# A change to a kernel

A Trainium2 kernel in raw Bass. Each change is traced through the code before it is run; then its result is given, and at the end why.

## The inputs

From the reference program:

~~~python
kernel_name = 'mk_lm_tower_d1_tok_ids512_r4_9efc51'
~~~

The reference program's inputs, by name, type and shape:

~~~text
x: int32 [32, 128]
itok_BS_0_21: int32 [32, 128]
L0_tok_W_embed: float32 [22, 128]
L0_tok_W_proj: float32 [128, 128]
L0_tok_b_proj: float32 [128]
L0_tok_W_gap: float32 [256]
L0_tok_b_gap: float32 [1]
L0_attn_Wq: float32 [8, 16]
L0_attn_Wk: float32 [8, 16]
L0_attn_Wv: float32 [8, 16, 16]
L0_attn_Wm: float32 [128, 128]
L0_ffn_Wg: float32 [128, 8]
L0_ffn_W: float32 [8, 128, 512]
L0_ffn_V: float32 [8, 128, 512]
L0_ffn_W2: float32 [8, 512, 128]
~~~

## The kernel

This version passes the check below. Parts that the changes do not touch are left out, as marked.

~~~python
import concourse.bass as bass
from concourse import mybir
from contextlib import ExitStack
def tower(nc, tok_x, tok_y, we_t, w_proj, b_proj, w_gap, b_gap, iota66, wqk_pl, wv_bd, w_m, w_g, w_up, v_up, w_down,
          eye, below, head_mask, row_consts, rank8, region0, out):
    f32 = mybir.dt.float32
    i32 = mybir.dt.int32
    ALU = mybir.AluOpType
    ACT = mybir.ActivationFunctionType
    AX = mybir.AxisListType
    NB, T, E = 32, 128, 128
    NV = we_t.shape[1]
    H = T // 2
    ROWS = 26
    BLKS = 5
    STEPS = ROWS * BLKS
    SKEW = 2
# ... lines 18 to 20 left out
    RT = BLKS * PITCH
    RING = 3 * ROWS
# ... lines 23 to 29 left out
    with ctx:
        def sb(name, shape, dt=f32):
            return ctx.enter_context(nc.sbuf_tensor(name, shape, dt))
        def pb(name, shape, dt=f32):
            return ctx.enter_context(nc.psum_tensor(name, shape, dt))
        def sem(name):
            return ctx.enter_context(nc.semaphore(name))
        th_dram = nc.dram_tensor("th_dram", (2, NB, T, T), f32).ap()
        g_dram = nc.dram_tensor("g_dram", (2, NB, T, T), f32).ap()
        x_dram = nc.dram_tensor("x_dram", (2, NB, T, T), f32).ap()
# ... lines 40 to 43 left out
        NQ = NB // 4
        TILES = 2 * NB * T // 128 + NX - 1
        HALF = NB // 2
        EARLY = 2 * HALF * T // 128 - NX + 1
# ... lines 48 to 82 left out
        run = sb("run", [128, NQ + 1, NX])
# ... lines 84 to 91 left out
        D = al("D", [128, 6 * H + 2 * RT * (H + 1) + (STEPS + RING + 3 * ROWS) * H])
        at, parts = 0, []
        for shape in ((2, 2, H), (2, H), (RT, H + 1), (RT, H + 1), (STEPS, H), (RING, H), (ROWS, 3, H)):
# ... lines 95 to 97 left out
            part = D[:, at:at + size]
            at += size
            parts.append(part.rearrange("p (a b c) -> p a b c", b=shape[1], c=shape[2]) if len(shape) == 3
                         else part.rearrange("p (a c) -> p a c", c=shape[1]))
        U, V, M, X, TH, N, C3 = parts
        free = D[:, at - (RING + 3 * ROWS) * H:at]
        tokx = TH[0:V3, SKEW:SKEW + NB * T // H, :].rearrange("p a c -> p (a c)").bitcast(i32)
# ... lines 105 to 107 left out
        ye = al("ye", [128, H + 2], i32)
        te = al("te", [128, H + 2])
# ... lines 110 to 120 left out
        gm = al("gm", [NV, NV])
        gpart = al("gpart", [NV, 3, NV], bf16)
        gleft = al("gleft", [NV, 2, NV])
        uv = al("uv", [NV, 2])
        cnt = al("cnt", [NV, 2, 4, NB])
        thr = al("thr", [T, NB, T])
        align.close()
        wup_hi, wup_lo, vup_hi, vup_lo = (
            sb(n, [128, NX, F], fr) for n in ("wup_hi", "wup_lo", "vup_hi", "vup_lo"))
        wdn = sb("wdn", [128, NX, FC, E])
        def parts_of(c):
            kind, e = c // NX, c % NX
            staged = stage[c % 2][:]
# ... lines 134 to 140 stand in the diff
        x1 = [sb(f"x1{k}", [T, 4, T]) for k in range(2)]
        xn = [sb(f"xn{k}", [T, 4, T]) for k in range(2)]
        xnt = [sb(f"xnt{k}", [128, 512]) for k in range(2)]
        rden = sb("rden", [128, T])
        heads_sb = sb("heads_sb", [128, 4, T])
        ybuf = sb("ybuf", [T, YR, T])
        ont = [sb(f"ont{k}", [128, 5 * T]) for k in range(2)]
        x3t = sb("x3t", [128, 512])
        sq = [sb(f"sq{k}", [128, 1024]) for k in range(3)]
        pt = [sb(f"pt{k}", [128, 1024]) for k in range(2)]
        qk_hi = sb("qk_hi", [128, 128], fr)
        qk_x = sb("qk_x", [128, 128])
        qk_k = sb("qk_k", [128, 128])
# ... lines 154 to 170 left out
        first = sb("first", [128, 4])
# ... lines 172 to 174 left out
        slot = sb("slot", [128, NQ, 2, 4], i32)
        tilesf = sb("tilesf", [128, TILES])
        tilf = sb("tilf", [128, 2, TILES])
        past = sb("past", [128, TILES, NX])
        ones8 = sb("ones8", [128, NX])
        xrow = [stage[k // 2][:, ROW * (k % 2):ROW * (k % 2) + ROW] for k in range(4)]
        yrow = [ybuf[:, k, :] for k in range(YR)]
        xcol_hi = [sb(f"xcol_hi{k}", [128, T], fr)[:, :] for k in range(2)]
        xcol_lo = [sb(f"xcol_lo{k}", [128, T], fr)[:, :] for k in range(2)]
        act_up = [sq[0][:, F * k:F * k + F] for k in range(2)]
        hid = [sq[1][:, F * k:F * k + F] for k in range(2)]
        hidt = xnt
        dest = sb("dest", [128, YR], i32)
        rowgate = sb("rowgate", [128, YR])
        ya = [sq[q // 2][:, 512 * (q % 2):512 * (q % 2) + 512].rearrange("p (b j) -> p b j", j=T)
# ... lines 190 to 196 stand in the diff
        s_cnt = sem("s_cnt")
        s_small = sem("s_small")
        s_smallv = sem("s_smallv")
        s_gyp = sem("s_gyp")
        s_gy = sem("s_gy")
        s_thp = sem("s_thp")
        s_thf = sem("s_thf")
        s_thr = sem("s_thr")
        s_th = [sem(f"s_th{c}") for c in range(BLKS)]
        s_gap = sem("s_gap")
        s_edge = sem("s_edge")
        s_init = sem("s_init")
# ... lines 209 to 212 left out
        s_lin = sem("s_lin")
# ... lines 214 to 216 left out
        s_lst = [sem(f"s_lst{c}") for c in range(BLKS)]
# ... lines 218 to 221 left out
        s_e2 = sem("s_e2")
        s_out = sem("s_out")
        s_ohy = sem("s_ohy")
        s_tokx = sem("s_tokx")
        s_thw = [sem(f"s_thw{c}") for c in range(BLKS)]
        s_qkh = sem("s_qkh")
        s_stage = [sem(f"s_stage{k}") for k in range(2)]
        s_whi = sem("s_whi")
        s_wlo = sem("s_wlo")
        s_wd = sem("s_wd")
        s_wraw = sem("s_wraw")
        s_sent = sem("s_sent")
        s_rkc = sem("s_rkc")
        s_xcl = sem("s_xcl")
        s_const = sem("s_const")
        s_consts = sem("s_consts")
        s_ldq = sem("s_ldq")
        s_half = sem("s_half")
        s_h0 = sem("s_h0")
        s_ldx = sem("s_ldx")
        s_dv = sem("s_dv")
        s_xn = sem("s_xn")
        s_var = sem("s_var")
        s_lnv = sem("s_lnv")
        s_root = sem("s_root")
        s_hs = sem("s_hs")
        s_hx = sem("s_hx")
        s_xntp = sem("s_xntp")
        s_xnt = sem("s_xnt")
        s_va = sem("s_va")
        s_qkp = sem("s_qkp")
        s_qk = sem("s_qk")
# ... lines 254 to 271 left out
        s_x3t = sem("s_x3t")
# ... lines 273 to 295 left out
        s_yl = [sem(f"s_yl{q}") for q in range(NQ)]
# ... lines 297 to 299 left out
        def need(eng, s, n):
            if n > 0:
                eng.wait_ge(s, n)
        def shifted(t, row, rows, second):
            a = t[:, row:row + rows, 0:H]
            return bass.AP(tensor=a.tensor, offset=a.offset, ap=[a.ap[0], [H + 1, rows], [1, second], [1, H]])
        def cells(t, s, lo, hi):
            return t[:, s, lo:hi]
        def span(c, h):
            lo, hi = max(c * ROWS, SKEW * h), min((c + 1) * ROWS, T + SKEW * h)
            return lo, hi
        def lane_rows(t, d, h, lo, hi):
            lo, hi = lo - SKEW * h, hi - SKEW * h
            a = t[d, :, lo:hi, :] if d == 0 else t[d, :, T - hi:T - lo, :][:, ::-1, :]
            return a[:, :, H * h:H * h + H]
        def slot_of(i, r):
            return i * PITCH + r
        def above(k):
            return ps[:, 7, H * (k % 2):H * (k % 2) + H]
        def weights_of(s):
            bank = 1 + s % 6
            return ps[:, bank, 0:3 * H].rearrange("p (a c) -> p a c", c=H)
# ... lines 322 to 329 left out
        for i in range(BLKS):
# ... lines 331 to 333 left out
            for e in range(ROWS + LAG):
                edges += 1
                of_m, of_x = edge_rows(e)
                if of_m:
                    m_edge[i, of_m + SKEW] = edges
                if of_x:
                    x_edge[i, of_x + SKEW] = edges
# ... lines 341 to 344 left out
        def quad(piece, n, ahead):
            if (n + ahead) % 4 == 0 and 0 <= n + ahead < NB:
                piece((n + ahead) // 4)
        def late(piece, n, ahead, by):
            q = (n + ahead) // 4
            if (n + ahead) % 4 == 0 and 0 <= q < NQ - 3:
                piece(q)
            q = (n + ahead + by) // 4
            if (n + ahead + by) % 4 == 0 and NQ - 3 <= q < NQ:
                piece(q)
        def pta(n):
            return n + (n + 1) // 2
        def ptd(n):
            return n // 2
        def at_tile(k):
            return slice(k, k + 1) if isinstance(k, int) else bass.ds(k, 1)
        def round_of(k, c):
            return 16 * (k // 4 + 1) if isinstance(k, int) else (k - c) * 4 + 16
        def sent_rows(k, w):
            return 16 * (k // YR + 1) if isinstance(k, int) else k - w + 16
        def over(a, n):
# ... lines 366 to 371 stand in the diff
                                                < min(span(BLKS - 1, h)[1], (BLKS - 1) * ROWS + b)
                                                for a, b in zip(LAST, LAST[1:]) for h in range(2))]
        @block.sync
        def _(sp):
            sp.dma_start(toky[:], tok_y.partition_broadcast(NV)).then_inc(s_tok, 16)
            sp.dma_start(tokx[:], tok_x.partition_broadcast(V3)).then_inc(s_tokx, 16)
            sp.wait_ge(s_thf, NQ)
            sp.wait_ge(s_thr, NQ)
            for c in range(BLKS):
                lo, hi = c * ROWS, min((c + 1) * ROWS, T)
                sp.dma_start(th_dram[0][:, lo:hi, :].rearrange("b i j -> i b j"), thf[lo:hi, :, :]).then_inc(s_thw[c], 16)
                sp.dma_start(th_dram[1][:, T - hi:T - lo, :].rearrange("b i j -> i b j"),
                             thr[T - hi:T - lo, :, :]).then_inc(s_thw[c], 16)
                sp.wait_ge(s_thw[c], 32)
                sp.wait_ge(s_cnt, 2)
                for h in range(2):
                    lo, hi = span(c, h)
                    for d in range(2):
# ... lines 390 to 423 stand in the diff
                sp.dma_start(xf[:], x_dram[0, b].rearrange("b i j -> i b j")).then_inc(s_ldx, 16)
                sp.dma_start(xb[:], x_dram[1, b].rearrange("b i j -> i b j")).then_inc(s_ldx, 16)
            def load_weights(c):
                kind, e = c // NX, c % NX
                need(sp, s_whi, c - 1)
                need(sp, s_wlo, c - 1)
                sp.dma_start(stage[c % 2][:], (w_up, v_up)[kind][e]).then_inc(s_stage[c % 2], 16)
# ... lines 431 to 438 stand in the diff
                    load_down(n - CHUNKS)
            sp.wait_ge(s_pad0, 2)
            sp.dma_start(xd_dram[NX * REG:NX * REG + 128, :], padt[:]).then_inc(s_padw, 16)
            sp.wait_ge(s_whi, CHUNKS)
            sp.wait_ge(s_wlo, CHUNKS)
            def pad(e):
                sp.wait_ge(s_counts, 1)
                row = sp.value_load(tili[0:1, 2, e:e + 1], min_val=0, max_val=NX * REG)
                sp.dma_start(xd_dram[bass.ds(row, 128), :], padt[:]).then_inc(s_padw, 16)
            def rows_sent(quads, tables):
                for k in range(8):
                    sp.wait_ge(s_sc[k], 16 * quads)
# ... lines 451 to 459 left out
            for k in range(UNROLLED):
                if k == EARLY:
                    rows_sent(NQ, 2)
# ... lines 463 to 473 left out
            for q in range(NQ):
                b = slice(4 * q, 4 * q + 4)
# ... lines 476 to 478 left out
            for q in range(NQ):
                b = slice(4 * q, 4 * q + 4)
                sp.wait_ge(s_fin, 2 * q + 2)
                sp.dma_start(out[b].rearrange("b i j -> i b j"), h1[:, b, :]).then_inc(s_out, 16)
            sp.wait_ge(s_out, 16 * NQ)
        @block.tensor
        def _(pe):
            def three(dst, a, b, first=True, last=True):
                nc.tensor.matmul(dst, a[0], b[0], start=first, stop=False)
# ... lines 488 to 496 left out
            for q in range(NQ):
# ... lines 498 to 500 left out
            for q in range(NQ):
# ... lines 502 to 506 left out
                m.then_inc(s_thp, 1)
            pe.wait_ge(s_cnt, 3)
            pe.wait_ge(s_thf, 1)
            pe.wait_ge(s_thr, 1)
            pe.wait_ge(s_const, 16 * 10)
            pe.wait_ge(s_thf, 2)
            pe.wait_ge(s_thr, 2)
            nc.tensor.matmul(ps[:, 1, 0:E], raw_v[:], raw_m[:], start=True, stop=True)
            nc.tensor.matmul(ps[:, 0, 0:1], cnt[:, 0].rearrange("p r b -> p (r b)"), uv[:, 0:1], start=True, stop=False)
            nc.tensor.matmul(ps[:, 0, 0:1], cnt[:, 1].rearrange("p r b -> p (r b)"), uv[:, 1:2],
                             start=False, stop=True).then_inc(s_small, 1)
            pe.wait_ge(s_zd, 1)
            pe.wait_ge(s_gap, 1)
# ... lines 520 to 526 stand in the diff
            def project(q):
# ... lines 528 to 533 stand in the diff
                m.then_inc(s_qkp, 1)
            def distances(n):
                q, k = n // 4, n % 4
                g = slice(32 * k, 32 * k + 32)
                pe.wait_ge(s_kx, q + 1)
                need(pe, s_sq, n)
                for c in range(2):
                    m = nc.tensor.matmul(ps[:, 3 + c, :], qs[q % 2][g, :], kx[q % 2][g, 512 * c:512 * c + 512],
                                         start=True, stop=True)
                m.then_inc(s_d, 1)
            def turn_and_attend(n):
                turned = n - 1
                q, k = turned // 4, turned % 4
# ... lines 547 to 563 left out
                if n > 0:
                    for h in [*range(0, NH, 2), *range(1, NH, 2)]:
                        bank, at = (1, 0) if k == 3 else (7, T + T * k)
                        nc.tensor.matmul(ps[16 * (h - h % 2):16 * (h - h % 2) + 32, bank, at:at + T],
# ... lines 568 to 572 left out
                                             start=False, stop=(k == 3 and h % 2 == 1))
                    m.then_inc(s_o, 1)
            def spread(q):
                pe.wait_ge(s_rden, q + 1)
                pe.wait_ge(s_num, 2 * q + 2)
                for k in range(4):
                    m = nc.tensor.matmul(ps[:, 1, T * k:T * k + T], heads_sb[:, k, :], rden[:], start=True, stop=True)
                m.then_inc(s_bc, 1)
            def merge(q):
                pe.wait_ge(s_on, q + 1)
                for k in range(4):
                    c = slice(T * k, T * k + T)
                    m = nc.tensor.matmul(ps[:, 1, c], ont[q % 2][:, T + T * k:2 * T + T * k], wm_sb[:], start=True, stop=True)
# ... lines 586 to 599 stand in the diff
                    m = nc.tensor.matmul(ps[:, 2, 256 + NX * k:256 + NX * k + NX], x3t[:, T * k:T * k + T], wg_sb[:],
                                         start=True, stop=True)
                m.then_inc(s_lgp, 1)
            def ranks(q):
                pe.wait_ge(s_msk, q + 1)
                nc.tensor.matmul(ps[:, 2, 320:320 + NX * 5], below_sb[:], msk[:, :, :].rearrange("p b e -> p (b e)"),
                                 start=True, stop=False)
                for j in range(4):
                    of_batch = msk[:, j, :]
                    m = nc.tensor.matmul(ps[:, 2, 320 + NX * (j + 1):320 + NX * 5], ones_sb[:],
                                         bass.AP(tensor=of_batch.tensor, offset=of_batch.offset,
                                                 ap=[of_batch.ap[0], [0, 4 - j], of_batch.ap[1]]), start=False, stop=(j == 3))
                m.then_inc(s_rkp, 1)
# ... lines 613 to 618 left out
            def up(k, c, e):
                pe.wait_ge(s_xc, k + 1)
                pe.wait_ge(s_xcl, k + 1)
                for n, hi, lo, free in ((3, wup_hi, wup_lo, s_silu), (4, vup_hi, vup_lo, s_hid)):
                    if not (isinstance(k, int) and k < 1):
                        pe.wait_ge(free, k)
                    m = three(ps[:, n, :], (xcol_hi[c % 2], xcol_lo[c % 2]),
                              [w[:, bass.ds(e, 1), :].rearrange("p e f -> p (e f)") for w in (hi, lo)])
# ... lines 627 to 644 left out
            def experts_begin():
# ... lines 646 to 650 left out
                pe.wait_ge(s_num, 2 * NQ)
# ... lines 652 to 654 left out
            def pe_tiles(first, count):
                places = range(count)
                expert = {0: expert_of(first)}
                for n in places:
                    k, c = first + n, n % 4
# ... lines 660 to 667 left out
                    if n + 1 < count and (not isinstance(k, int) or k + 1 < TILES):
                        expert[n + 1] = expert_of(k + 1)
                    if not isinstance(k, int) or k >= 2:
                        down(k - 2, (c + 2) % 4, expert[n - 2])
            pe.wait_ge(s_const, 16 * 10)
            pe.wait_ge(s_consts, 6)
            pe.wait_ge(s_wraw, 1)
            for n in STEPS_OF_ATTENTION:
                pair(distances, n, 2)
                if 0 <= n <= NB:
                    turn_and_attend(n)
                k = n - START
                if k >= 0:
# ... lines 681 to 692 stand in the diff
                if k >= 1:
                    turn(k - 1, (k + 3) % 4)
                if k >= 2:
                    down(k - 2, (k + 2) % 4, expert.pop(k - 2))
                late(ranks, n, -15, 1)
            pe.wait_ge(s_table, 2)
            with pe.Fori(UNROLLED, ROUNDS_END, 8) as t:
                pe_tiles(t, 8)
            pe_tiles(ROUNDS_END, TILES - ROUNDS_END + 2)
        @block.scalar
        def _(act):
            for dst, src in ((wet_sb[:], we_t), (wproj_sb[:], w_proj), (bproj_sb[:], b_proj),
                             (wgap_sb[:], w_gap), (bgap_sb[:], b_gap), (iota_sb[:], iota66)):
# ... lines 706 to 732 left out
            def to_right_half(i, e):
                of_m, of_x = edge_rows(e)
                if of_m is not None:
                    act.wait_ge(s_row, i * ROWS + of_m)
                    m, m_to = M[0:64, slot_of(i, of_m), H:H + 1], M[64:128, slot_of(i, of_m + SKEW), 0:1]
                if of_x is not None:
                    act.wait_ge(s_lin, i * ROWS + of_x)
                    x, x_to = X[0:64, slot_of(i, of_x), H:H + 1], X[64:128, slot_of(i, of_x + SKEW), 0:1]
                if of_m is not None and of_x is not None:
                    edge(beside(m_to, x_to), beside(m, x))
                elif of_m is not None:
                    edge(m_to, m)
                else:
                    edge(x_to, x)
            for i in range(BLKS):
                if i > 0:
                    act.wait_ge(s_ren, 4 * i)
                    first = slot_of(i, 0)
                    edge(beside(M[64:128, first + SKEW, 0:1], X[64:128, first + SKEW, 0:1]),
                         beside(M[0:64, first, H:H + 1], X[0:64, first, H:H + 1]))
                for e in range(ROWS + LAG):
# ... lines 754 to 759 stand in the diff
                act.wait_ge(s_var, k)
                nc.scalar.activation(lnv[:, c, 0:n, :], var[:, c, 0:n, :], ACT.Ln).then_inc(s_lnv, 1)
                act.wait_ge(s_lnv, k)
                nc.scalar.activation(r1[:, c, 0:n, :], lnv[:, c, 0:n, :], ACT.Exp, scale=-0.5).then_inc(s_root, 1)
            rounds = [0]
            def posterior(q):
                act.wait_ge(s_e2, q + 1)
                nc.scalar.activation(h0q[q % 2][:], h0q[q % 2][:], ACT.Exp).then_inc(s_half, 1)
            def root_first(q):
                rounds[0] += 1
                root(rounds[0], 0, 2)
            def root_second(q):
# ... lines 772 to 775 left out
            def tokens_high(q):
                act.wait_ge(s_xntp, q + 1)
                need(act, s_qkp, q - 1)
                nc.scalar.activation(xnt[q % 2][:], ps[:, 0, :], ACT.Copy).then_inc(s_xnt, 1)
# ... lines 780 to 788 left out
            def qk_high(q):
                act.wait_ge(s_qkp, q + 1)
                need(act, s_qk, q)
                nc.scalar.activation(qk_hi[:], ps[:, 2, 0:T], ACT.Copy).then_inc(s_qkh, 1)
# ... lines 793 to 814 left out
            def inputs(q):
                act.wait_ge(s_x3tp, q + 1)
                need(act, s_lgp, q)
                nc.scalar.activation(x3t[:], ps[:, 0, :], ACT.Copy).then_inc(s_x3t, 1)
            def gates(q):
                act.wait_ge(s_df, q + 1)
                if q < NQ - 3:
# ... lines 822 to 833 left out
                nc.scalar.activation(act_up[c % 2], ps[:, 3, :], ACT.Silu).then_inc(s_silu, 1)
            def hidden_turned(k, c):
                act.wait_ge(s_htp, k + 1)
                if not (isinstance(k, int) and k < 2):
                    act.wait_ge(s_dn, k - 1)
                nc.scalar.activation(hidt[c % 2][:], ps[:, 5, :], ACT.Copy).then_inc(s_ht, 1)
            def act_tile(k, c, head=False, tail=0):
                if tail < 2:
                    silu(k, c)
                if tail < 1:
                    columns(k + 1, (c + 1) % 4)
                if not (head and k < 1) and tail < 3:
# ... lines 846 to 860 stand in the diff
                    columns(0, 0)
                k = n - START
                if 0 <= k < UNROLLED:
                    act_tile(k, k % 4, head=True)
            with act.Fori(UNROLLED, ROUNDS_END, 4) as t:
                for c in range(4):
                    act_tile(t + c, c)
            for k in range(ROUNDS_END, TILES + 1):
                act_tile(k, k % 4, tail=max(0, k - TILES + 2))
        @block.gpsimd
        def _(pool):
            pool.memset(padt[:], 0.0).then_inc(s_pad0, 1)
# ... lines 873 to 877 left out
            pool.memset(M[:, :, 0:1], NEG)
            pool.memset(X[:, :, 0:1], X0)
            pool.memset(X[:, 0, 1:H + 1], X0)
# ... lines 881 to 885 left out
            pool.memset(M[0:64, 0, 1:H + 1], NEG)
            pool.memset(M[0:64, 0, 0:1], 0.0)
            pool.memset(TH[0:64, T:STEPS, :], 0.0).then_inc(s_init, 1)
            pool.wait_ge(s_init, 2)
            pool.memset(M[64:128, 0, 1:H + 1], 0.0)
            pool.memset(TH[64:128, 0, :], 0.0)
            pool.memset(TH[64:128, 1, :], -NEG).then_inc(s_init, 1)
            for i in range(BLKS):
                for k in range(ROWS):
                    s, at = i * ROWS + k, slot_of(i, k)
                    n = N[:, s % RING, :]
                    pool.wait_ge(s_add, i * ADDS + k + 1)
                    pool.tensor_tensor(C3[:, k, 0:2, :], shifted(M, at, 1, 2),
                                       bass.AP(tensor=n.tensor, offset=n.offset,
                                               ap=[n.ap[0], [H, 1], [0, 2], [1, H]]),
                                       ALU.subtract).then_inc(s_diff, 1)
                    pool.tensor_tensor(C3[:, k, 2, :], M[:, at + 1, 0:H], n, ALU.subtract).then_inc(s_diff, 1)
            for c in range(BLKS):
                pool.wait_ge(s_lst[c], stored[c])
# ... lines 905 to 920 left out
            def inputs_normed(q):
                pool.wait_ge(s_hs, q + 1)
                for k in range(4):
                    m = pool.tensor_scalar(h1[:, 4 * q + k, :], h0q[q % 2][:, k, :], hs[:, q % 2, 0, k:k + 1],
                                           hs[:, q % 2, 1, k:k + 1], ALU.mult, ALU.add)
                m.then_inc(s_hx, 1)
            def weights(c):
                hi, lo, staged = parts_of(c)
                pool.wait_ge(s_stage[c % 2], 16 * (c // 2 + 1))
                pool.tensor_copy(hi, staged).then_inc(s_whi, 1)
                pool.wait_ge(s_whi, c + 1)
                pool.tensor_tensor(lo, staged, hi.bitcast(f32), ALU.subtract).then_inc(s_wlo, 1)
            def keys_of_heads(q):
                pool.wait_ge(s_qk, q + 1)
# ... lines 935 to 938 left out
                pool.wait_ge(s_x3, q + 1)
                pool.tensor_copy(pay[q % 3][:, :, 1, 0:E], pay[q % 3][:, :, 0, 0:E]).then_inc(s_x3c, 1)
            def sent(q):
                if q + 3 >= NQ:
                    return
                for k in range(8):
                    pool.wait_ge(s_sc[k], 16 * q + 16)
                pool.engine_nop().then_inc(s_sent, 1)
            def scatter(k, w):
                pool.wait_ge(s_dest, k + 1)
                pool.wait_ge(s_y, k + 1)
                pool.nop(nofuse=True)
# ... lines 951 to 960 stand in the diff
                    weights(n + 1)
                if n >= SCATTERS_FROM:
                    scatter(n - SCATTERS_FROM, (n - SCATTERS_FROM) % YR)
            for k in range(START + UNROLLED - SCATTERS_FROM, UNROLLED):
                scatter(k, k % YR)
            with pool.Fori(UNROLLED, YROUNDS_END, YR) as t:
                for j in range(YR):
                    scatter(t + j, (UNROLLED + j) % YR)
            for k in range(YROUNDS_END, TILES):
                scatter(k, k % YR)
        @block.vector
        def _(dve):
# ... lines 973 to 994 left out
            V_.reduce_sum(cnt[:, 1, 0, :], ohy[:, :].rearrange("p (b i) -> p b i", i=T), AX.X).then_inc(s_cnt, 1)
# ... lines 996 to 1000 left out
            V_.reduce_sum(cnt[:, 0, 0, :], ohx[0:NV, :].rearrange("p (b i) -> p b i", i=T), AX.X).then_inc(s_cnt, 1)
# ... lines 1002 to 1014 left out
            def row(t, s):
                return cells(t, s, 1, H + 1)
            for i in range(BLKS):
                def best_from_above(k):
                    at = slot_of(i, k)
# ... lines 1020 to 1022 left out
                    nc.vector.scalar_tensor_tensor(above(k), cells(M, at, 0, H), n2a[:, 0:1], row(M, at),
                                                   ALU.add, ALU.max).then_inc(s_above, 1)
                def weigh(k):
                    at = slot_of(i, k)
                    need(dve, s_lin, i * ROWS + k)
# ... lines 1028 to 1030 left out
                    x = shifted(X, at, 1, 2)
                    x = bass.AP(tensor=x.tensor, offset=x.offset, ap=[x.ap[0], x.ap[2], x.ap[3]])
                    nc.vector.tensor_tensor(U[:, k % 2], x, weights_of(i * ROWS + k)[:, 0:2, :], ALU.mult).then_inc(s_weigh, 1)
                def best_of_row(k):
                    s, at = i * ROWS + k, slot_of(i, k + 1)
# ... lines 1036 to 1040 left out
                    nc.vector.tensor_tensor_scan(row(M, at), above(k), TH[:, s, :], cells(M, at, 0, 1),
                                                 ALU.max, ALU.subtract).then_inc(s_row, 1)
                def sums(of_n, of_v):
                    if of_n is not None:
                        s = i * ROWS + of_n
                        dve.wait_ge(s_row, s + 1)
                        if of_n == 0 and i > 2:
                            dve.wait_ge(s_lst[i - 3], stored[i - 3])
                        m, th, n = row(M, slot_of(i, of_n + 1)), TH[:, s, :], N[:, s % RING, :]
# ... lines 1050 to 1058 left out
                def sum_of_row(k):
                    at = slot_of(i, k + 1)
# ... lines 1061 to 1063 left out
                    nc.vector.tensor_tensor_scan(row(X, at), weights_of(i * ROWS + k)[:, 2, :], V[:, k % 2, :], cells(X, at, 0, 1),
                                                 ALU.mult, ALU.add).then_inc(s_lin, 1)
# ... lines 1066 to 1076 left out
                if i < BLKS - 1:
                    def from_row(t, r):
                        a = t[:, slot_of(i, ROWS) + r, :]
                        return bass.AP(tensor=a.tensor, offset=a.offset, ap=[a.ap[0], [1, H + 2]])
                    dve.wait_ge(s_lin, (i + 1) * ROWS)
                    dve.wait_ge(s_edge, x_edge[i, ROWS + 1])
                    nc.vector.tensor_scalar(ye[:], from_row(X, 0).bitcast(i32), EXPONENT, None,
# ... lines 1084 to 1086 left out
                    nc.vector.tensor_scalar(from_row(X, 2).bitcast(i32), from_row(X, 0).bitcast(i32), MANTISSA, X0_BITS,
                                            ALU.bitwise_and, ALU.bitwise_or).then_inc(s_ren, 1)
                    dve.wait_ge(s_ren, 4 * i + 2)
                    nc.vector.tensor_tensor(from_row(M, 2), from_row(M, 0), te[:], ALU.add).then_inc(s_ren, 1)
            z = slot_of(BLKS - 1, ROWS)
            ends = slice(64, 96)
            dve.wait_ge(s_lin, STEPS)
            V_.tensor_scalar(xz[ends, :].bitcast(i32), X[ends, z, H:H + 1].bitcast(i32), MANTISSA, X0_BITS,
                             ALU.bitwise_and, ALU.bitwise_or).then_inc(s_zm, 1)
            V_.tensor_scalar(yz[ends, :], X[ends, z, H:H + 1].bitcast(i32), EXPONENT, None,
                             ALU.bitwise_and).then_inc(s_zm, 1)
            dve.wait_ge(s_zm, 2)
            link(V_.tensor_scalar(tz[ends, :], yz[ends, :], -float(X0_BITS), LN2 / ONE, ALU.add, ALU.mult))
            link(V_.scalar_tensor_tensor(mz[ends, :], tz[ends, :], n2a[ends, 0:1], M[ends, z, H:H + 1], ALU.add, ALU.add))
            dve.wait_ge(s_zl, 1)
            total = lz[ends, 0:1]
            V_.scalar_tensor_tensor(zdiag[ends, :],
                                    bass.AP(tensor=total.tensor, offset=total.offset, ap=[total.ap[0], [0, NB]]),
                                    mz[ends, 0:1], eye_sb[ends, ends], ALU.add, ALU.mult).then_inc(s_zd, 1)
            dve.wait_ge(s_zp, 1)
            link(V_.tensor_scalar(nvt[:], ps[:, 0, 0:NB], -1.0, LNX0, ALU.mult, ALU.add))
            def log_posterior(q):
                h = h0q[q % 2]
# ... lines 1110 to 1116 stand in the diff
                dve.wait_ge(s_ldx, 32 * (q + 1))
                link(V_.scalar_tensor_tensor(xf[:], xf[:], 1.0 / X0, xb[:, :, ::-1], ALU.mult, ALU.mult))
                dve.wait_ge(s_half, q + 1)
                V_.tensor_tensor(h[:], xf[:], h[:], ALU.mult).then_inc(s_h0, 1)
            def moments(c, src):
                for k in range(4):
                    m = V_.bn_stats(st6[:, k, :], src(k))
                link(m)
                for k in range(4):
                    m = V_.bn_aggr(mv[:, c, k, :], st6[:, k, :])
                link(m)
                m = V_.tensor_scalar(var[:, c, 0, :], mv[:, c, :, 1], EPS, None, ALU.add)
                if c == 0:
# ... lines 1130 to 1140 left out
            def first_moments(q):
                dve.wait_ge(s_h0, q + 1)
                moments(0, lambda k: h0q[q % 2][:, k, :])
            def first_norms(q):
                h = h0q[q % 2]
# ... lines 1146 to 1155 left out
            def queries_keys(q):
                dve.wait_ge(s_qkh, q + 1)
# ... lines 1158 to 1162 left out
                V_.tensor_scalar(qk_k[:], qk_x[:], rowc_sb[:, 3:4], rowc_sb[:, 4:5], ALU.mult, ALU.add).then_inc(s_qk, 1)
            def nearest(n):
                dve.wait_ge(s_sq, n + 1)
                need(dve, s_p, n - 2)
                V_.tensor_reduce(mn[:, n % 3, :], sq[n % 3][:].rearrange("p (h s) -> p h s", s=T), AX.X, ALU.min).then_inc(s_mn, 1)
# ... lines 1168 to 1179 left out
            def residual(q):
                dve.wait_ge(s_rp, q + 1)
                dve.wait_ge(s_hx, q + 1)
                b = slice(4 * q, 4 * q + 4)
# ... lines 1184 to 1195 left out
            def pick(src, k):
                link(V_.tensor_reduce(top[:, k, :], src, AX.X, ALU.max))
                link(V_.tensor_tensor(eq[:], src, over(top[:, k, :], NX), ALU.is_equal))
                link(V_.tensor_tensor(eq[:], eq[:], each(rank8_sb[:], 4), ALU.mult))
                link(V_.tensor_reduce(first[:], eq[:], AX.X, ALU.max))
                link(V_.tensor_tensor(ohk[:, k], each(rank8_sb[:], 4), over(first[:], NX), ALU.is_equal))
            def logits():
                return ps[:, 2, 256:288].rearrange("p (b e) -> p b e", e=NX)
            def choose_first(q):
                dve.wait_ge(s_lgp, q + 1)
                pick(logits(), 0)
            def choose_second(q):
                link(V_.scalar_tensor_tensor(lg2[:], ohk[:, 0], -1e30, logits(), ALU.mult, ALU.add))
                pick(lg2[:], 1)
                V_.tensor_tensor(msk[:, 0:4, :], ohk[:, 0], ohk[:, 1], ALU.add).then_inc(s_msk, 1)
# ... lines 1211 to 1217 stand in the diff
            def places(q):
                dve.wait_ge(s_rkc, q + 1)
                both = ohk[:, :, :, :].rearrange("p j b e -> p j (b e)")
                link(V_.tensor_tensor(both, both, each(rank[:].rearrange("p b e -> p (b e)"), 2), ALU.mult))
                link(V_.tensor_reduce(slotf[:], ohk[:], AX.X, ALU.add))
                V_.tensor_copy(slot[:, q], slotf[:]).then_inc(s_slot, 1)
            def gate_weights(q):
                V_.tensor_copy(pay[q % 3][:, :, :, E:E + 1].rearrange("p b j o -> p b (j o)"), tokf[:, 4 * q:4 * q + 4, :])
                weights = [pay[q % 3][:, :, j, E + 1:ROW].rearrange("p b o -> p (b o)") for j in range(2)]
                dve.wait_ge(s_ex, q + 1)
                if q < NQ - 3:
                    link(V_.tensor_scalar(gate[:, 0, :], gate[:, 1, :], 1.0, None, ALU.add))
# ... lines 1230 to 1235 left out
            def tile_experts(first, count):
                at = slice(0, count)
                link(V_.tensor_tensor_scan(ends, ones8[:], tiles, 0.0, ALU.mult, ALU.add))
                link(V_.tensor_tensor(past[:, at, :], over(tilesf[:, at], NX), each(ends, count), ALU.is_ge))
                link(V_.tensor_reduce(tilf[:, 0, at], past[:, at, 0:NX - 1], AX.X, ALU.add))
                V_.tensor_copy(tili[:, 1, first:first + count], tilf[:, 0, at])
            def tile_jumps(gap, count):
                at = slice(0, count)
                link(V_.tensor_tensor(past[:, at, :], past[:, at, :], each(gap, count), ALU.mult))
                link(V_.tensor_reduce(tilf[:, 1, at], past[:, at, :], AX.X, ALU.add))
            def early_counts():
                V_.memset(ones8[:], 1.0)
                V_.tensor_copy(tilesf[:], tili[:, 3, 0:TILES])
                dve.wait_ge(s_rkc, NQ // 2)
                link(V_.tensor_tensor(counts, run[:, NQ // 2, :], region_sb[:], ALU.subtract))
# ... lines 1251 to 1254 left out
            def early_tiles():
                tile_experts(0, EARLY)
                tile_jumps(jump, EARLY)
                at = slice(0, EARLY)
                link(V_.tensor_tensor(tilf[:, 1, at], tilf[:, 1, at], tilesf[:, at], ALU.add))
                V_.tensor_scalar(tili[:, 0, at], tilf[:, 1, at], 128.0, None, ALU.mult).then_inc(s_table, 1)
# ... lines 1261 to 1264 left out
            def all_counts():
                dve.wait_ge(s_rkc, NQ)
                V_.tensor_copy(tili[:, 2, 0:NX], run[:, NQ, :]).then_inc(s_counts, 1)
                link(V_.tensor_tensor(counts, run[:, NQ, :], region_sb[:], ALU.subtract))
# ... lines 1269 to 1278 left out
            def other_rows():
                tile_jumps(jump, TILES - EARLY)
                at = slice(0, TILES - EARLY)
                link(V_.scalar_tensor_tensor(tilf[:, 1, at], tilf[:, 1, at], done[:, 0:1], tilesf[:, at], ALU.add, ALU.add))
                V_.tensor_scalar(tili[:, 0, EARLY:TILES], tilf[:, 1, at], 128.0, float(NX * REG),
# ... lines 1284 to 1304 left out
                if not (isinstance(k, int) and k < YR):
                    dve.wait_ge(s_ys[w], sent_rows(k, w) - 16)
                V_.tensor_scalar(yrow[w], ps[:, 7, 0:E], rowgate[:, w:w + 1], None, ALU.mult).then_inc(s_y, 1)
            def dve_tile(k, c, w, head=False, tail=0):
                if tail < 2:
                    hidden(k, c)
                if tail < 1:
                    column_low(k + 1, (c + 1) % 4)
                if tail < 2:
                    destination(k, c, w)
                if not (head and k < 2):
                    gated(k - 2, (w + YR - 2) % YR)
# ... lines 1317 to 1334 stand in the diff
                for at, part in ((TABLE_AT, early_counts), (TABLE_AT, early_tiles), (TABLE_AT + 2, early_done),
                                 (NB + 12, all_counts), (NB + 13, other_counts), (NB + 14, other_tiles), (NB + 15, other_rows)):
                    if n == at:
                        part()
                if n == START - 1:
                    column_low(0, 0)
                k = n - START
                if 0 <= k < UNROLLED:
                    dve_tile(k, k % 4, k % YR, head=True)
            with dve.Fori(UNROLLED, YROUNDS_END, YR) as t:
                for j in range(YR):
                    dve_tile(t + j, j % 4, (UNROLLED + j) % YR)
            for k in range(YROUNDS_END, TILES + 2):
                dve_tile(k, k % 4, k % YR, tail=max(0, k - TILES + 2))
            for q in range(NQ):
                b = slice(4 * q, 4 * q + 4)
# ... lines 1351 to 1354 left out
def kernel(**inputs):
# ... lines 1356 to 1375 left out
    for h in range(NH):
        r = slice(HD * h, HD * h + HD)
# ... lines 1378 to 1405 left out
~~~

## The check

Each version is built for the chip and then run in the instruction-level simulator with its race detector on. The run must end, and the outputs must be finite and agree with the reference within bounds. A version can fail by a data race, a semaphore race, a deadlock, NaN or inf, wrong values, a read of memory that it has not written, or a refusal by the build. The simulator fills memory that was never written with NaN and refuses most reads of bytes that still belong to an earlier tile. The race detector takes semaphore waits and drains, with what follows from them, as order. Queue order serves between TensorE's matmuls and transposes, except in the row-tile case below; on another engine it does not order a compute instruction's write after an earlier compute instruction's read, whatever the distance. It also counts as data races, when nothing orders them, two engines on one PSUM bank and 32-partition quadrant, reads included; two matmuls from different row tiles of one tiling mode into one bank and quadrant; and two Pool instructions in which different Q7 cores both read or both write the same 16 partitions, the cores being counted from each operand's start partition. A wait on an engine's compute instruction covers its earlier compute instructions. Most reads of SBUF or PSUM bytes last written under another tensor's name are refused, padding included.

## Change 1, to the kernel above

~~~diff
--- before.py
+++ after.py
@@ -134,7 +134,7 @@
             hi, lo = ((wup_hi, wup_lo), (vup_hi, vup_lo))[kind]
             return hi[:, e, :], lo[:, e, :], staged
         h0q = [sb(f"h0q{k}", [T, 4, T]) for k in range(2)]
-        gb = sb("gb", [T, 4, T])
+        gb = [sb(f"gb{k}", [T, 4, T]) for k in range(2)]
         xf = sb("xf", [T, 4, T])
         xb = sb("xb", [T, 4, T])
         stage = [sb(f"stage{k}", [128, F]) for k in range(2)]
@@ -190,7 +190,7 @@
               for q in range(NQ - 2)] + [t[:, :, :] for t in x1]
         yb = [t.rearrange("p (b j) -> p b j", j=T) if len(t.shape) == 2 else t for t in
               [pt[0][:, 0:512], pt[0][:, 512:1024], pt[1][:, 0:512], pt[1][:, 512:1024],
-               h0q[0][:, :, :], h0q[1][:, :, :], gb[:, :, :], xf[:, :, :]]]
+               h0q[0][:, :, :], h0q[1][:, :, :], gb[0][:, :, :], xf[:, :, :]]]
         s_in = sem("s_in")
         s_tok = sem("s_tok")
         s_oh = sem("s_oh")
@@ -366,6 +366,21 @@
             return bass.AP(tensor=a.tensor, offset=a.offset, ap=[a.ap[0], a.ap[1], [0, n]])
         def each(a, n):
             return bass.AP(tensor=a.tensor, offset=a.offset, ap=[a.ap[0], [0, n], a.ap[1]])
+        def store_rows(eng, c, first, end, gauge=True, linear=True):
+            for h in range(2):
+                lo, hi = span(c, h)
+                lo, hi = max(lo, c * ROWS + first), min(hi, c * ROWS + end)
+                if lo >= hi:
+                    continue
+                at = slot_of(c, lo - c * ROWS + 1)
+                for d in range(2):
+                    lanes = slice(64 * h + 32 * d, 64 * h + 32 * d + 32)
+                    rows = M[lanes, at:at + hi - lo, 1:H + 1] if d else N[lanes, lo % RING:lo % RING + hi - lo, :]
+                    if gauge:
+                        eng.dma_start(lane_rows(g_dram, d, h, lo, hi), rows).then_inc(s_lst[c], 16)
+                    if linear:
+                        eng.dma_start(lane_rows(x_dram, d, h, lo, hi),
+                                      X[lanes, at:at + hi - lo, 1:H + 1]).then_inc(s_lst[c], 16)
         CHUNKS = 2 * NX
         LAST = (0, 12, 19, ROWS - SKEW, ROWS)
         stored = [128] * (BLKS - 1) + [64 * sum(max(span(BLKS - 1, h)[0], (BLKS - 1) * ROWS + a)
@@ -390,34 +405,21 @@
                         lane = 64 * h + 32 * d
                         sp.dma_start(TH[lane:lane + 32, lo:hi, :],
                                      lane_rows(th_dram, d, h, lo, hi)).then_inc(s_th[c], 16)
-            def store_rows(c, first, end):
-                for h in range(2):
-                    lo, hi = span(c, h)
-                    lo, hi = max(lo, c * ROWS + first), min(hi, c * ROWS + end)
-                    if lo >= hi:
-                        continue
-                    at = slot_of(c, lo - c * ROWS + 1)
-                    for d in range(2):
-                        lanes = slice(64 * h + 32 * d, 64 * h + 32 * d + 32)
-                        gauge = M[lanes, at:at + hi - lo, 1:H + 1] if d else N[lanes, lo % RING:lo % RING + hi - lo, :]
-                        sp.dma_start(lane_rows(g_dram, d, h, lo, hi), gauge).then_inc(s_lst[c], 16)
-                        sp.dma_start(lane_rows(x_dram, d, h, lo, hi),
-                                     X[lanes, at:at + hi - lo, 1:H + 1]).then_inc(s_lst[c], 16)
             for c in range(BLKS - 1):
                 sp.wait_ge(s_lin, ROWS * (c + 1))
-                store_rows(c, 0, ROWS)
+                store_rows(sp, c, 0, ROWS)
             for first, end in zip(LAST, LAST[1:]):
                 sp.wait_ge(s_lin, STEPS - ROWS + end)
-                store_rows(BLKS - 1, first, end)
+                store_rows(sp, BLKS - 1, first, end, linear=(first < LAST[2]))
             for c in range(BLKS):
                 sp.wait_ge(s_lst[c], stored[c])
             def load_gauge(q):
                 need(sp, s_xn, q - 1)
                 need(sp, s_hx, q - 1)
-                need(sp, s_e2, q)
+                need(sp, s_e2, q - 1)
                 b = slice(4 * q, 4 * q + 4)
                 sp.dma_start(h0q[q % 2][:], g_dram[0, b].rearrange("b i j -> i b j")).then_inc(s_ldq, 16)
-                sp.dma_start(gb[:], g_dram[1, b].rearrange("b i j -> i b j")).then_inc(s_ldq, 16)
+                sp.dma_start(gb[q % 2][:], g_dram[1, b].rearrange("b i j -> i b j")).then_inc(s_ldq, 16)
             def load_linear(q):
                 need(sp, s_h0, q)
                 b = slice(4 * q, 4 * q + 4)
@@ -431,8 +433,8 @@
             def load_down(e):
                 sp.dma_start(wdn[:, e, :, :], w_down[e].rearrange("(c p) n -> p c n", p=128)).then_inc(s_wd, 16)
             for n in STEPS_OF_ATTENTION:
-                quad(load_linear, n, 14)
-                quad(load_gauge, n, 17)
+                quad(load_linear, n, 10)
+                quad(load_gauge, n, 13)
                 if 0 <= n + 3 < CHUNKS:
                     load_weights(n + 3)
                 if CHUNKS <= n < CHUNKS + NX:
@@ -520,7 +522,7 @@
             nc.tensor.matmul(ps[:, 0, 0:NB], ones_f[64:96, :], zdiag[64:96, :], start=True, stop=True).then_inc(s_zp, 1)
             def turn_tokens(q):
                 pe.wait_ge(s_xn, q + 1)
-                need(pe, s_x3t, q - 4)
+                need(pe, s_x3t, q - 3)
                 for k in range(4):
                     m = nc.tensor.transpose(ps[:, 0, T * k:T * k + T], xn[q % 2][:, k, :], eye_sb[:])
                 m.then_inc(s_xntp, 1)
@@ -528,6 +530,7 @@
                 r = q % 2
                 pe.wait_ge(s_xnt, q + 1)
                 need(pe, s_msk, q - 4)
+                need(pe, s_rkc, q - 4)
                 for k in range(4):
                     m = nc.tensor.matmul(ps[32 * k:32 * k + 32, 2, 0:T], wqk_sb[:], xnt[r][:, T * k:T * k + T],
                                          start=True, stop=True)
@@ -586,14 +589,14 @@
                 m.then_inc(s_rp, 1)
             def turn_inputs(q):
                 pe.wait_ge(s_x3, q + 1)
-                pe.wait_ge(s_xnt, min(q + 5, NQ))
+                pe.wait_ge(s_xnt, min(q + 4, NQ))
                 need(pe, s_x3t, q)
                 for k in range(4):
                     m = nc.tensor.transpose(ps[:, 0, T * k:T * k + T], pay[q % 3][:, k, 0, 0:E], eye_sb[:])
                 m.then_inc(s_x3tp, 1)
             def gate_logits(q):
                 pe.wait_ge(s_x3t, q + 1)
-                pe.wait_ge(s_qk, min(q + 5, NQ))
+                pe.wait_ge(s_qk, min(q + 4, NQ))
                 need(pe, s_msk, q)
                 need(pe, s_rkc, q)
                 for k in range(4):
@@ -681,12 +684,12 @@
                     expert[k] = expert_of(k)
                     up(k, k % 4, expert[k])
                     column(k + 1, (k + 1) % 4)
-                quad(turn_tokens, n, 8)
+                quad(turn_tokens, n, 5)
                 quad(spread, n, -5)
-                late(gate_logits, n, -13, 1)
+                quad(gate_logits, n, -12)
                 quad(merge, n, -6)
                 quad(turn_inputs, n, -10)
-                quad(project, n, 5)
+                quad(project, n, 4)
                 if n == START - 1:
                     experts_begin()
                     column(0, 0)
@@ -754,6 +757,10 @@
                     to_right_half(i, e)
                     if 0 <= e - 2 < ROWS:
                         coefficients(i, e - 2)
+            act.wait_ge(s_lin, STEPS - SKEW)
+            store_rows(act, BLKS - 1, LAST[2], LAST[3], gauge=False)
+            act.wait_ge(s_lin, STEPS)
+            store_rows(act, BLKS - 1, LAST[3], LAST[4], gauge=False)
             act.wait_ge(s_zm, 2)
             nc.scalar.activation(lz[64:96, :], xz[64:96, :], ACT.Ln, scale=2.0 ** 60).then_inc(s_zl, 1)
             def root(k, c, n):
@@ -846,15 +853,15 @@
                     hidden_turned(k - 1, (c + 3) % 4)
             for n in STEPS_OF_ATTENTION:
                 pair(square, n, 2)
-                quad(root_first, n, 9)
-                quad(qk_high, n, 4)
+                quad(root_first, n, 5)
+                quad(qk_high, n, 3)
+                quad(tokens_high, n, 4)
                 pair(exponentials, n, 1)
                 pair(turned, n, 0)
                 quad(numerators, n, -4)
                 quad(root_second, n, -8)
-                quad(tokens_high, n, 7)
                 quad(inputs, n, -11)
-                quad(posterior, n, 13)
+                quad(posterior, n, 9)
                 quad(values, n, 2)
                 quad(gates, n, -15)
                 if n == START - 1:
@@ -951,10 +958,10 @@
                 pool.indirect_dma_start(y_dram, bass.IndirectOffsetOnAxis(dest[:, w:w + 1], 0), yrow[w], None,
                                         bounds_check=2 * NB * T - 1, oob_is_err=False).then_inc(s_ys[w], 16)
             for n in STEPS_OF_ATTENTION:
-                quad(keys_of_heads, n, 4)
                 quad(sent, n, -20)
+                quad(keys_of_heads, n, 3)
                 quad(copy_inputs, n, -10)
-                quad(inputs_normed, n, 9)
+                quad(inputs_normed, n, 5)
                 if n >= 16 and (n - 16) // 4 < NQ:
                     send((n - 16) // 4, n % 4)
                 if 0 <= n + 1 < CHUNKS:
@@ -1110,7 +1117,7 @@
                 dve.wait_ge(s_ldq, 32 * (q + 1))
                 for k in range(4):
                     m = V_.scalar_tensor_tensor(h[:, k, :], h[:, k, :], nvt[:, 4 * q + k:4 * q + k + 1],
-                                                gb[:, k, ::-1], ALU.add, ALU.add)
+                                                gb[q % 2][:, k, ::-1], ALU.add, ALU.add)
                 m.then_inc(s_e2, 1)
             def posterior(q):
                 h = h0q[q % 2]
@@ -1211,7 +1218,7 @@
                 V_.tensor_tensor(gate[:, 0, :], top[:, 1, :], top[:, 0, :], ALU.subtract).then_inc(s_df, 1)
             def read_ranks(q):
                 dve.wait_ge(s_rkp, q + 1)
-                dve.wait_ge(s_qkh, min(q + 6, NQ))
+                dve.wait_ge(s_qkh, min(q + 5, NQ))
                 need(dve, s_rkc, q)
                 V_.tensor_tensor(rank[:], ps[:, 2, 320:320 + 4 * NX].rearrange("p (b e) -> p b e", e=NX), each(run[:, q, :], 4), ALU.add)
                 V_.tensor_tensor(run[:, q + 1, :], ps[:, 2, 320 + 4 * NX:320 + 5 * NX], run[:, q, :], ALU.add).then_inc(s_rkc, 1)
@@ -1317,18 +1324,18 @@
             for n in STEPS_OF_ATTENTION:
                 pair(nearest, n, 2)
                 late(read_ranks, n, -16, 1)
-                quad(queries_keys, n, 4)
+                quad(queries_keys, n, 3)
                 quad(residual, n, -7)
                 late(second_moments, n, -7, -1)
-                quad(log_posterior, n, 15)
                 pair(turned, n, 0)
                 quad(normalise, n, -5)
                 quad(second_norms, n, -9)
                 late(choose_first, n, -14, 1)
                 quad(choose_second, n, -14)
-                quad(first_norms, n, 9)
-                quad(posterior, n, 12)
-                quad(first_moments, n, 10)
+                quad(first_norms, n, 5)
+                quad(posterior, n, 8)
+                quad(log_posterior, n, 12)
+                quad(first_moments, n, 6)
                 quad(denominators, n, -4)
                 late(places, n, -16, 1)
                 quad(gate_weights, n, -16)
~~~

### Trace

1. The hunks in order.
 - `gb` becomes two `[T, 4, T]` buffers.
 - `yb[6]` now views `gb[0]`.
 - `store_rows` is hoisted, with `gauge` and `linear` switches. It uses M, N, X, g_dram, x_dram and `s_lst[c]`.
 - SP's last-block stores drop the X part for segments from 19. ACT issues those two X stores instead.
 - `load_gauge`: `need(sp, s_e2, q)` becomes `q - 1`, and the target becomes `gb[q % 2]`.
 - SP lookahead: linear 14 to 10, gauge 17 to 13.
 - `turn_tokens` needs `s_x3t` q-3. `project` also needs `s_rkc` q-4.
 - `turn_inputs` and `gate_logits` wait for q+4 where they had q+5.
 - PE, ACT, Pool and DVE pieces move to new steps.
 - `log_posterior` reads `gb[q % 2]`. `read_ranks` waits `s_qkh` at q+5.

2. Space: the second `gb` adds 4*128*4 = 2048 bytes per partition. The full total cannot be formed from the printed lines, and the growth is small.

3. Do the split stores still add up on `s_lst[4]`? `stored[4]` counts 64 per nonempty (segment, h).
 - Segments 0..12 and 12..19: SP issues gauge and linear for both d, 4*16 = 64.
 - Segments 19..24 and 24..26: SP issues gauge only, 32. ACT issues linear only, 32.
 - For h=0, `span` is 104..128, so segment 24..26 is empty in both callers. For h=1 it is 128..130 in both.
 
 The totals agree, and the waits on this semaphore are for the full total, so sharing it between two issuers is harmless.

4. Does ACT read X rows before they exist? It waits `s_lin` 130-2 = 128 for steps 104+19..104+23 and 130 for the last two, the same thresholds as SP's. X[:, at.., 1:H+1] is written by the DVE scan that increments `s_lin`. Legal and ordered: ACT may issue a plain DMA.

5. Buffer reuse in `load_gauge(q)`. `gb[q%2]` was last read by `log_posterior(q-2)`, whose increment makes `s_e2` q-1, which is the new threshold. `h0q[q%2]` was last used by quad q-2, covered by `s_xn` q-1 and `s_hx` q-1. The data reuse closes for q >= 2. At q=0 and q=1 no earlier quad has used the buffers.

6. Queue cycles? A piece q with lookahead a runs at n = 4q - a.
 - SP: gauge(q) at 4q-13, linear(q) at 4q-10.
 - DVE: `log_posterior` 4q-12, `posterior` 4q-8, `first_moments` 4q-6, `first_norms` 4q-5.
 - ACT: `posterior` 4q-9, `root_first` 4q-5, `tokens_high` 4q-4, `qk_high` 4q-3.
 - PE: `turn_tokens` 4q-5, `project` 4q-4.
 
 At DVE step 4q-12, `posterior(q-1)` precedes `log_posterior(q)`. It needs linear(q-1), issued at 4q-14, ahead of gauge(q). Gauge(q) needs `first_norms(q-2)` at DVE 4q-13, before `log_posterior(q)`. No cycle appears.

7. Banks 0 and 2.
 - `turn_tokens(q)` needs `inputs(q-4)`. Its producer `turn_inputs(q-4)` is at PE 4q-6, one step earlier. `turn_inputs(q)` at 4q+10 waits for `tokens_high(q+3)` at 4q+8.
 - `gate_logits(q)` and `project(q+4)` share PE step 4q+12. Can DVE read the logits while `project(q+4)` writes bank 2? DVE runs `queries_keys(q+4)` at 4q+13, which waits `s_qkh` q+5, hence after that project and its ACT read. `choose_first(q)` follows at 4q+14.
 - `project(q+5)` at 4q+16 needs `s_rkc` q+1, so `read_ranks(q)` is done. `read_ranks(q)` waits `s_qkh` q+5, so `qk_high(q+4)` is out of bank 2. The new `s_rkc` need closes this side.

8. Semaphore `s_ldq`: each `load_gauge` adds two 16s, and `log_posterior(q)` does `dve.wait_ge(s_ldq, 32 * (q + 1))`. Question: can the loads of q and q+1 be in flight together? The old `need(sp, s_e2, q)` held load q until `log_posterior(q-1)` had passed its wait. The new threshold is one lower, so something else has to order them.
 - Middle trip q=4: SP waits `s_xn` 3, incremented by `first_norms(2)` at DVE step 3. `log_posterior(3)` stands at DVE step 0, earlier on that engine. A wait on `first_norms(2)` covers it, so the wait for 128 has been met before load 4 is issued. Closed.
 - Last trip q=7: `s_xn` 6 comes from `first_norms(5)` at step 15, and `log_posterior(6)` is at step 12. Closed.
 - q=2: `s_xn` 1 comes from `first_norms(0)` at step -5, and `log_posterior(1)` is at -8. Closed.
 - q=1: `need(sp, s_xn, 0)`, `need(sp, s_hx, 0)` and `need(sp, s_e2, 0)` emit nothing, because `need` waits only for n > 0. Formerly the third was `s_e2` 1.

9. What stands on SP between gauge(0) and gauge(1)? Gauge(0) is at n=-13 and linear(0) at n=-10, whose `need(sp, s_h0, 0)` is also empty. Weight loads begin at n=-3. Gauge(1) comes at n=-9. So SP issues four DMAs on `s_ldq`, into h0q[0], gb[0], h0q[1] and gb[1], with no wait among them. `log_posterior(0)` waits for 32 of a possible 64. The Trainium skill's DMA page says completion is not FIFO per issuing engine, and that two in-flight DMAs sharing a semaphore let a later one's partial increments satisfy the earlier one's wait. Thus 32 can be reached by increments of h0q[1] or gb[1] while h0q[0] or gb[0] is still landing. The finding stands. The same gap leaves the read of h0q[0] and gb[0] unordered with its DMA writes, a data race that follows from it.

10. `s_ldx` for comparison: linear(1) still needs `s_h0` 1, so its pairs stay separate.

11. Weighing: stores, bank sharing and queue order close. The certain fault is the wait for `s_ldq` 32 that different DMAs' increments can meet. It is met at the first `log_posterior`, and the unordered read is its consequence. The forecast is a semaphore race.

Verdict before the run: it fails with a semaphore race (chance of passing: 5 in 100).

### Result

The version failed with a semaphore race.

~~~text
SemaphoreRace: DVE (I-10610) waits for semaphore $157 s_ldq >= 32, which can be met by SP (I-163) (incremented it to 16), SP (I-164) (incremented it to 32) and also by SP (I-167) (incremented it to 48), SP (I-168) (incremented it to 64): on hardware the wait may pass after either.
~~~

## Trying a fix

Steps 8 and 9 found this. SP I-163 and I-164 are `load_gauge(0)`, I-167 and I-168 `load_gauge(1)`, all on `s_ldq` with no wait between; DVE I-10610 waits for 32. `need(sp, s_e2, q)` must return, so `load_gauge(1)` follows `log_posterior(0)`. Later quads already have that order through `s_xn`; no extra semaphore is needed.

~~~diff
--- before.py
+++ after.py
@@ -417,5 +417,5 @@
                 need(sp, s_xn, q - 1)
                 need(sp, s_hx, q - 1)
-                need(sp, s_e2, q - 1)
+                need(sp, s_e2, q)
                 b = slice(4 * q, 4 * q + 4)
                 sp.dma_start(h0q[q % 2][:], g_dram[0, b].rearrange("b i j -> i b j")).then_inc(s_ldq, 16)
~~~

For q = 1 SP now waits for `s_e2` 1, which follows the wait for 32, so increments 48 and 64 come later. That wait needs only `load_gauge(0)`, issued earlier, so no cycle arises. For larger q the wait follows from `s_xn`. Both `gb` buffers, the split stores and the new schedule stay. The remaining risk is a second fault in the moved pieces or left-out lines that the first one hid. Chance of passing: 80 in 100.

The patched version passed the check.

The pass confirms that the restored wait closes the race (not run on a chip). "must return" is too strong: one `s_ldq` per parity would also do. "needs only `load_gauge(0)`" is false: `log_posterior(0)` also follows `dve.wait_ge(s_zp, 1)`. The patch orders more than needed and gives up overlapping loads 0 and 1, the freedom the second `gb` gave; with this wait one `gb` would again be enough. That `s_xn` orders later quads rests on left-out lines of `first_norms`.

## Why change 1 failed

A wait for a count of DMA increments is safe only if every increment it does not count is ordered after the wait or after the increments it counts. The message applies this rule, and the Trainium skill's DMA page supports it: completion is not FIFO per issuing engine. Before the change, `need(sp, s_e2, q)` supplied the order at q=1. A chip could read `h0q[0]` or `gb[0]` before it has landed (not run).

The trace in hindsight. The forecast was right, and by the real cause. Step 9 decided it, with the empty `need` calls at q=1, and the message bears it out. Step 8's clearing of q=2, 4 and 7 through `s_xn` is not tested by either run: the message concerns only the wait for 32, and the patch orders every load through `s_e2` as well. It rests on left-out lines of `first_norms`. The patched version's pass settles, for the simulator, the doubts over bank sharing, queue cycles and the split X stores. The data race in step 9 is a consequence of the same early wait. With the order restored, that wait again means that load 0 has landed.

To carry over. When a load is double-buffered by loosening its reuse wait by one trip, check on the first trips, where `need` emits nothing, whether two loads can be in flight on one completion semaphore while a consumer waits for a partial count.
